# A change to a kernel

A Trainium2 kernel in raw Bass. Each change is traced through the code before it is run; then its result is given, and at the end why.

## The inputs

From the reference program:

~~~python
kernel_name = 'mk_lm_tower_d2_tok_ids256_r4_ddc9a3'
~~~

The reference program's inputs, by name, type and shape:

~~~text
x: int32 [32, 512]
L0_tok_token_W: float32 [128, 64]
L0_tok_pe: float32 [128, 64]
L0_attn_Wq: float32 [64, 64]
L0_attn_Wk: float32 [64, 64]
L0_ffn_route_id: int32 [64]
L0_ffn_Wi: float32 [128, 64]
L0_ffn_bi: float32 [128]
L0_ffn_Wr: float32 [2, 16, 128, 128]
L0_ffn_br: float32 [2, 16, 128]
L0_ffn_Ws: float32 [2, 1, 128, 128]
L0_ffn_bs: float32 [2, 1, 128]
L0_ffn_Wo: float32 [64, 128]
L0_ffn_bo: float32 [64]
L1_attn_Wq: float32 [64, 64]
L1_attn_bq: float32 [64]
L1_attn_Wk: float32 [64, 64]
L1_attn_bk: float32 [64]
L1_attn_Wv: float32 [64, 64]
L1_attn_bv: float32 [64]
L1_attn_Wo: float32 [64, 64]
L1_attn_bo: float32 [64]
L1_ffn_Wg: float32 [64, 8]
L1_ffn_bg: float32 [8]
L1_ffn_W1: float32 [8, 64, 128]
L1_ffn_b1: float32 [8, 128]
L1_ffn_W2: float32 [8, 128, 64]
L1_ffn_b2: float32 [8, 64]
~~~

## The kernel

This version passes the check below. Parts that the changes do not touch are left out, as marked.

~~~python
from contextlib import ExitStack
import numpy as np
import concourse.bass as bass
from concourse import mybir
F32 = mybir.dt.float32
F32R = mybir.dt.float32r
BF16 = mybir.dt.bfloat16
I32 = mybir.dt.int32
ALU = mybir.AluOpType
ACT = mybir.ActivationFunctionType
AX = mybir.AxisListType.X
P = 128
NSEQ, SEQ, D = 32, 512, 64
NT = SEQ // P
HID = 128
NEXP0, NLAY0 = 16, 2
NEXP1, TOPK = 8, 2
VOCAB = 128
SEP_ID, PAD_ID = 13, 1
EPS = 1e-5
HOTS = 4
PARTS = 3
# ... lines 23 to 29 stand in the diff
UP = (2, 3, 4, 7)
BACK = D + 2
WIDE = NEXP1 * HID
SCALE = D ** -0.5
GROUP = SEQ * NSEQ // 64
NG = SEQ // GROUP
WROW = HID + 1
NONE, TAKEN = -3e38, 3e38
OFF = -(2.0 ** 100)
HEAD = [("tok", D), ("pe", HOTS * D), ("iota", 1), ("row", 1), ("ident", P), ("sel", NSEQ), ("mod", NT)]
PLAIN = [("wx", WIDE + HID + NEXP1), ("ct", P),
         ("wq0", P), ("wk0", P), ("wq1", P), ("wk1", P), ("wv", P), ("wo1", D + 1),
         ("cq0", 1), ("ck0", 1), ("cq1", 1), ("ck1", 1), ("cv", 1),
         ("c0", 2 * (D + 1)), ("b2", D), ("w2", NEXP1 * D),
         ("wo0", D), ("bo0", 1), ("ws", NLAY0 * WROW)]
def columns():
    at, n = {}, 0
    for name, width in HEAD + PLAIN:
        at[name] = (n, n + width)
        n += width
    return at, n
# ... lines 51 to 60 stand in the diff
        self.x2_ready = sem(f"{tag}_x2_ready")
        self.h_done = sem(f"{tag}_h_done")
class AttentionSignals(NormSignals):
    def __init__(self, sem, tag):
        super().__init__(sem, tag)
        self.q_ps = sem(f"{tag}_q_ps")
        self.qh_ready = sem(f"{tag}_qh_ready")
        self.ql_ready = sem(f"{tag}_ql_ready")
        self.s_ps = sem(f"{tag}_s_ps")
        self.max_ready = sem(f"{tag}_max_ready")
        self.m_ps = sem(f"{tag}_m_ps")
        self.m_ready = sem(f"{tag}_m_ready")
        self.st_ps = sem(f"{tag}_st_ps")
# ... lines 74 to 104 left out
def sweep(eng, body, start=0, first=4, last=NSEQ - 6):
    for i in range(start, first):
        body(i, i % 2)
    with eng.Fori(first // 2, last // 2) as pair:
        body(pair * 2, 0)
        body(pair * 2 + 1, 1)
    for i in range(last, NSEQ):
        body(i, i % 2)
def sweep4(eng, body, first=4, last=NSEQ - 8):
    for i in range(first):
        body(i, i % 2, i % 4)
    with eng.Fori(first // 4, last // 4) as four:
        for k in range(4):
            body(four * 4 + k, k % 2, k)
    for i in range(last, NSEQ):
        body(i, i % 2, i % 4)
def known(i):
    return isinstance(i, int)
def has(i):
    return not known(i) or i < NSEQ
def tower_kernel(nc, tokens, route, pack, experts, out):
    at, width = columns()
    n_head = at[HEAD[-1][0]][1]
    with ExitStack() as ctx:
        def sb(name, shape, dt=F32):
            return ctx.enter_context(nc.sbuf_tensor(name, shape, dt))
        def ps(name):
            return ctx.enter_context(nc.psum_tensor(name, [P, 512], F32))
        def sem(name):
            return ctx.enter_context(nc.semaphore(name))
        H = sb("H", [P, NSEQ, NT, D])
# ... lines 136 to 138 left out
        WR = sb("WR", [P, 2, NG, NLAY0 * WROW])
        WS = sb("WS", [P, NLAY0 * WROW])
        WC = sb("WC", [P, 2, NG, NLAY0 * WROW])
        AH = sb("AH", [P, 2, P], F32R)
        AL = sb("AL", [P, 2, P], F32R)
        R1 = sb("R1", [P, 2 * (D + 1)])
        GHL = sb("GHL", [P, 2 * NEXP1], F32R)
        T3 = sb("T3", [P, 1 + HOTS, PARTS, D], BF16)
        rest = sb("rest", [P, 1 + HOTS, D])
        SELB = sb("SELB", [P, NSEQ], BF16)
        SELP = sb("SELP", [P, NSEQ, NSEQ], BF16)
        IDX = sb("IDX", [P, NT, P], BF16)
        PDX = sb("PDX", [P, NT, P], BF16)
# ... lines 152 to 158 stand in the diff
        pad = sb("pad", [P, NT * NSEQ])
        carry = sb("carry", [P, NT * NSEQ])
        skip = sb("skip", [P, NT * NSEQ])
        kept = sb("kept", [P, NT * NSEQ])
        inner = sb("inner", [P, NT * NSEQ])
        run = sb("run", [P, NT * NSEQ])
        pos = sb("pos1", [P, NT * NSEQ])
        idn = sb("idn", [P, NSEQ * NT], BF16)
# ... lines 167 to 176 stand in the diff
        K2 = sb("K2", [P, 2, SEQ], F32R)
        QH = sb("QH", [P, 2, SEQ], F32R)
        Q2 = sb("Q2", [P, 2, SEQ], F32R)
        PT = sb("PT", [P, 2, NT, SEQ])
        nmax = sb("nmax", [P, 2, NT], F32R)
        rec = sb("rec", [P, NT])
        ON = sb("ON", [P, NT, D])
        OT = sb("OT", [P, 2, HALF])
        F0 = sb("F0", [P, 2, SEQ])
        F1 = sb("F1", [P, 2, SEQ])
        F2 = sb("F2", [P, 2, SEQ])
        G = PT[:, :, :, :].rearrange("p a t n -> p (a t) n")
        g16 = sb("g16", [P, NT, 2 * NEXP1])
        top = sb("top", [P, NT, NEXP1])
        took = sb("took", [P, NT, 2 * NEXP1])
        MK = sb("MK", [P, NT, P], BF16)
        bank = [ps(f"bank{k}") for k in range(8)]
        def w(name, rows=P):
            a, b = at[name]
            return W[0:rows, a:b]
        def f32(ap):
            return ap.bitcast(F32)
        def hb(i):
            return H[:, bass.ds(i, 1), :, :].rearrange("p a t d -> p (a t) d")
        def over(ap, n):
            return ap.unsqueeze(2).to_broadcast([P, NT, n])
        tok_in, head_in, pack_in, route_in = sem("tok_in"), sem("head_in"), sem("pack_in"), sem("route_in")
        high_set, low_set, centred = sem("high_set"), sem("low_set"), sem("centred")
        routed_in = [sem("routed_in0"), sem("routed_in1")]
        stored, early_set = sem("stored"), sem("early_set")
        ids_turned, pos_turned, idx_ready, pdx_ready = (
# ... lines 208 to 214 stand in the diff
        oh_ready, op_ready, emb_ready, h0_ready = sem("oh_ready"), sem("op_ready"), sem("emb_ready"), sem("h0_ready")
        a0, a1 = AttentionSignals(sem, "a0"), AttentionSignals(sem, "a1")
        f0, f1 = RoutedSignals(sem, "f0"), MixtureSignals(sem, "f1")
        block = ctx.enter_context(nc.Block())
        @block.sync
        def _(sp):
            sp.dma_start(tk[:, :].rearrange("p (s t) -> p s t", t=NT),
                         tokens.rearrange("s (p t) -> p s t", t=NT)).then_inc(tok_in, 16)
            sp.dma_start(W[:, 0:n_head], pack[:, 0:n_head]).then_inc(head_in, 16)
            step = -(-(width - n_head) // PIECES)
            for a in range(n_head, width, step):
                b = min(a + step, width)
                sp.dma_start(W[:, a:b], pack[:, a:b]).then_inc(pack_in, 16)
            sp.dma_start(route_sb[:, :], route).then_inc(route_in, 16)
            def load_experts(i, par):
                if not known(i) or i >= 2:
                    sp.wait_ge(f0.wc_ready, i - 1)
                for g in range(NG):
                    expert = sp.value_load(route_sb[0:1, bass.ds(i * NG + g, 1)], min_val=0, max_val=NEXP0 - 1)
                    sp.dma_start(WR[:, par, g, :],
                                 experts[bass.ds(expert, 1), :, :].rearrange("a p n -> p (a n)"))\
                        .then_inc(routed_in[par], 16)
            sp.wait_ge(route_in, 16)
            sweep(sp, load_experts)
            out_rows = out.rearrange("b (p t) d -> p b (t d)", t=NT)
            def store(i, par):
                sp.wait_ge(f1.h_done, i + 1)
                sp.dma_start(out_rows[:, bass.ds(i, 1), :],
                             H[:, bass.ds(i, 1), :, :].rearrange("p a t d -> p a (t d)")).then_inc(stored, 16)
            sweep(sp, store)
            sp.wait_ge(stored, 16 * NSEQ)
        @block.gpsimd
# ... lines 247 to 307 stand in the diff
            norms(f1, a1, None, 3)
        @block.scalar
        def _(act):
            sc_ = nc.scalar
            def embed(i):
                act.wait_ge(emb_ready, i + 1)
                sc_.activation(hb(i), bank[6 + i % 2][:, 0:NT * D].rearrange("p (t d) -> p t d", t=NT),
                               ACT.Copy).then_inc(h0_ready, 1)
            act.wait_ge(head_in, 16)
            sc_.activation(IB[:, :], w("ident"), ACT.Copy).then_inc(early_set, 1)
            sc_.activation(SELB[:, :], w("sel"), ACT.Copy).then_inc(early_set, 1)
            sc_.activation(SELP[:, :, :], w("sel").unsqueeze(2).to_broadcast([P, NSEQ, NSEQ]),
# ... lines 320 to 333 left out
            sc_.activation(WL[D:P, 0:WIDE].rearrange("p (e n) -> p e n", e=NEXP1),
                           w("ident")[D:P, D:D + NEXP1].unsqueeze(2).to_broadcast([P - D, NEXP1, HID]),
                           ACT.Copy, scale=-OFF).then_inc(high_set, 1)
            for i in range(EARLY + HIGHS + 2, NSEQ - 2):
                embed(i)
            def evac_x(s, i, par):
                act.wait_ge(s.xt_ready, i + 1)
                if (s is a0 or s is a1) and (not known(i) or i >= 2):
                    act.wait_ge(s.st_ps, i * NT - 4)
                elif s is f0 and known(i) and i < 2:
                    act.wait_ge(a0.st_ps, (NSEQ - 1 + i) * NT)
                elif s is f1 and known(i) and i < 2:
                    act.wait_ge(a1.st_ps, (NSEQ - 1 + i) * NT)
                sc_.activation(X2[:, par, :], bank[0][:, :], ACT.Copy).then_inc(s.x2_ready, 1)
            def evac_x_on(s, after, i, par):
                if has(i):
                    evac_x(s, i, par)
                else:
                    evac_x(after, i - NSEQ, par)
            def evac_o(s, before, src, i, par):
                if s is f1:
# ... lines 355 to 359 left out
                elif before is not None:
                    act.wait_ge(before.back_ps, NSEQ - 1 + i)
                if s is f0:
                    ins = sc_.activation(OT[:, par, :], src[:, 0:HALF], ACT.Identity, bias=w("bo0"))
                else:
                    ins = sc_.activation(OT[:, par, :], src[:, 0:HALF], ACT.Copy)
                ins.then_inc(s.ot_ready, 1)
            def attention(s, before, after, layer, meanwhile):
                def evac_q(i, par):
                    act.wait_ge(s.q_ps, i + 1)
                    sc_.activation(QH[:, par, :], bank[1][:, :], ACT.Copy).then_inc(s.qh_ready, 1)
                if before is None:
                    evac_x(s, 0, 0)
                    for i in range(NSEQ - 2, NSEQ):
                        embed(i)
                evac_q(0, 0)
                if before is None:
                    evac_x(s, 1, 1)
                def body(i, par):
                    if not known(i) or i >= 1:
                        evac_o(s, before, bank[6], i - 1, 1 - par)
                    act.wait_ge(s.m_ps, i + 1)
                    act.wait_ge(s.ql_ready, i + 1)
                    sc_.activation(Q2[0:1, par, :], bank[7][0:1, :], ACT.Copy).then_inc(s.m_ready, 1)
                    if has(i + 1):
                        evac_q(i + 1, 1 - par)
                    for kt in range(NT):
                        act.wait_ge(s.st_ps, i * NT + (kt + 1))
                        if kt == 0 and (not known(i) or i >= 2):
                            act.wait_ge(s.o_ps, i - 1)
                        sc_.activation(PT[:, par, kt, :], bank[4 + kt % 2][:, :], ACT.Exp,
                                       scale=SCALE).then_inc(s.e_ready, 1)
                    evac_x_on(s, after, i + 2, par)
                sweep(act, body)
                meanwhile()
                evac_o(s, before, bank[6], NSEQ - 1, 1)
# ... lines 396 to 398 left out
            attention(a0, None, f0, 0, lambda: ffn0_in(0, 0))
            def ffn0(i, par):
                evac_x_on(f0, a1, i + 2, par)
                if has(i + 1):
                    ffn0_in(i + 1, 1 - par)
                if not known(i) or i >= 2:
                    evac_o(f0, a0, bank[4], i - 2, par)
                act.wait_ge(f0.l0_ps, i + 1)
                act.wait_ge(f0.wc_ready, i + 1)
                for g in range(NG):
                    ins = sc_.activation(group(F1[:, par, :], g), group(bank[2][:, :], g), ACT.Relu,
                                         bias=WC[:, par, g, HID:HID + 1])
                ins.then_inc(f0.h1_ready, 1)
# ... lines 412 to 414 left out
            evac_o(f0, a0, bank[4], NSEQ - 2, 0)
            evac_o(f0, a0, bank[4], NSEQ - 1, 1)
            attention(a1, f0, f1, 1, lambda: None)
# ... lines 418 to 429 left out
            def ffn1(i, par):
                for e in range(4):
                    gelu(i, e)
                if not known(i) or i >= 1:
                    evac_o(f1, a1, bank[6 - par], i - 1, 1 - par)
                for e in range(4, NEXP1):
                    gelu(i, e)
                if has(i + 1):
                    masks(i + 1, 1 - par)
                if has(i + 2):
                    evac_x(f1, i + 2, par)
            sweep(act, ffn1)
            evac_o(f1, a1, bank[6], NSEQ - 1, 1)
        @block.vector
        def _(dve):
            v = nc.vector
            count = [0]
            def link(ins):
                count[0] += 1
                ins.then_inc(dve_chain, 1)
                dve.wait_ge(dve_chain, count[0])
            def blocks(dst, src):
                return v.tensor_tensor(dst[:, :, :], src[:, 0:P].unsqueeze(1).to_broadcast([P, NT, P]),
                                       over(w("mod"), P), ALU.mult)
# ... lines 454 to 459 left out
            count[0] += 1
            dve.wait_ge(dve_chain, count[0])
# ... lines 462 to 467 left out
            link(v.tensor_tensor_scan(carry[:, :], pad[:, :], sep[:, :], 0.0, ALU.mult, ALU.max))
            link(v.tensor_tensor(skip[:, 1:], pad[:, 1:], carry[:, :-1], ALU.mult))
            dve.wait_ge(ids_turned, 1)
            blocks(IDX, bank[0]).then_inc(idx_ready, 1)
            link(v.tensor_scalar(kept[:, :], skip[:, :], -1.0, 1.0, ALU.mult, ALU.add))
            link(v.tensor_tensor_scan(run[:, :], inner[:, :], kept[:, :], 0.0, ALU.mult, ALU.add))
            link(v.scalar_tensor_tensor(pos[:, :], skip[:, :], -2.0 * NSEQ, run[:, :], ALU.mult, ALU.add))
            v.tensor_scalar(posn[:, :].rearrange("p (s t) -> p s t", t=NT), by_step(pos[:, :]), -1.0, None,
                            ALU.add).then_inc(pos_ready, 1)
# ... lines 477 to 480 left out
            link(v.tensor_tensor(rest[:, :, :], tables, T3[:, :, 0, :], ALU.subtract))
            link(v.tensor_copy(T3[:, :, 1, :], rest[:, :, :]))
            v.tensor_tensor(T3[:, :, 2, :], rest[:, :, :], T3[:, :, 1, :], ALU.subtract).then_inc(parts_ready, 1)
            def one_hots(i):
                if i % HOTS == 0:
                    q = i // HOTS
                    dve.wait_ge(pos_spread, q + 1)
                    if q >= 2:
                        dve.wait_ge(emb_ready, i - HOTS)
                    v.tensor_scalar(OP[:, q % 2, :], bank[4][:, :], w("row"), None, ALU.is_equal).then_inc(op_ready, 1)
                dve.wait_ge(ids_spread, i + 1)
                if i >= HOTS:
                    dve.wait_ge(emb_ready, i - HOTS + 1)
                v.tensor_scalar(OH[:, i % HOTS, :], bank[2 + i % 2][:, :], w("iota"), None,
# ... lines 495 to 519 stand in the diff
                                          ("wk1", "ck1", D), ("wv", "cv", D + 1)):
                    kept_ = w(name, rows).rearrange("p (a d) -> p a d", a=2)[:, :, 1:D]
                    v.tensor_scalar(kept_, kept_, w(first, rows), None, ALU.subtract).then_inc(centred, 1)
            def products():
                dve.wait_ge(fused_ready, 1)
                dve.wait_ge(consts_set, CONSTS)
                v.tensor_copy(WS[:, :], w("ws"))
                v.tensor_copy(AH[:, 0, :], bank[0][:, 0:P])
                v.tensor_copy(R1[0:D, 0:D + 1], bank[5][0:D, 0:D + 1])
                v.tensor_copy(R1[D:P, D + 1:2 * D + 2], bank[5][D:P, 0:D + 1])
                link(v.tensor_copy(AH[:, 1, :], bank[1][:, 0:P]))
                for l in range(NLAY0):
                    v.tensor_tensor(WS[:, l * WROW:l * WROW + HID], WS[:, l * WROW:l * WROW + HID],
                                    w("ident"), ALU.add)
                v.tensor_tensor(AL[:, 0, :], bank[0][:, 0:P], f32(AH[:, 0, :]), ALU.subtract)
                v.tensor_tensor(AL[:, 1, :], bank[1][:, 0:P], f32(AH[:, 1, :]), ALU.subtract).then_inc(prod_read, 1)
            def low_weights():
                dve.wait_ge(high_set, HIGHS)
                lows = [(WL[0:D, 0:SEQ], bank[0][0:D, :], WH[0:D, 0:SEQ]),
                        (WL[0:D, SEQ:WIDE], bank[1][0:D, :], WH[0:D, SEQ:WIDE]),
                        (WL[:, WIDE:WIDE + HID], bank[5][:, 0:HID], WH[:, WIDE:WIDE + HID]),
                        (GHL[:, NEXP1:2 * NEXP1], bank[5][:, HID:HID + NEXP1], GHL[:, 0:NEXP1])]
                for low, full, high in lows:
                    v.tensor_tensor(low, full, f32(high), ALU.subtract).then_inc(low_set, 1)
            for i in range(NSEQ):
                one_hots(i)
                if i == CENTRE:
                    centre_weights()
                if i == LOWER:
                    low_weights()
                if i == FUSED:
# ... lines 551 to 568 stand in the diff
                                    ALU.subtract).then_inc(s.ql_ready, 1)
                def maxima(i, par, tiles):
                    for t in tiles:
                        dve.wait_ge(s.s_ps, i * NT + (t + 1))
                        v.tensor_reduce(nmax[:, par, t:t + 1], bank[2 + t % 2][:, :], axis=AX, op=ALU.max,
                                        negate=True).then_inc(s.max_ready, 1)
                def finish(i, par):
                    o = bank[7][:, 0:NT * BACK].rearrange("p (t d) -> p t d", t=NT)
                    dve.wait_ge(s.back_ps, i + 1)
                    c = base + i * 2
                    v.reciprocal(rec[:, :], o[:, :, D]).then_inc(dve_chain, 1)
                    dve.wait_ge(dve_chain, c + 1)
                    v.tensor_tensor(ON[:, :, :], o[:, :, 0:D], over(rec[:, :], D), ALU.mult).then_inc(dve_chain, 1)
                    dve.wait_ge(dve_chain, c + 2)
                    v.tensor_tensor(hb(i), hb(i), ON[:, :, :], ALU.add).then_inc(s.h_done, 1)
                low_parts(0, 0)
                maxima(0, 0, range(NT))
                def body(i, par):
                    if has(i + 1):
                        low_parts(i + 1, 1 - par)
# ... lines 589 to 598 stand in the diff
            dve.wait_ge(h0_ready, NSEQ)
            def experts_of(i, par):
                if not known(i) or i >= 2:
                    dve.wait_ge(f0.l1_ps, i - 1)
                    dve.wait_ge(f0.h1_ready, i - 1)
                    dve.wait_ge(f0.h2_ready, i - 1)
                dve.wait_ge(routed_in[par], i * (8 * NG) + (16 - 8 * par) * NG)
# ... lines 606 to 612 stand in the diff
            def layer1(i, par):
                dve.wait_ge(f0.l1_ps, i + 1)
                for g in range(NG):
                    ins = v.tensor_scalar(group(F2[:, par, :], g), group(bank[3][:, :], g),
                                          WC[:, par, g, WROW + HID:WROW + HID + 1], 0.0, ALU.add, ALU.max)
                ins.then_inc(f0.h2_ready, 1)
            def add_back(s, i):
                dve.wait_ge(s.back_ps, i + 1)
                src = bank[0] if s is f1 else bank[7]
                v.tensor_tensor(hb(i), hb(i), src[:, 0:NT * D].rearrange("p (t d) -> p t d", t=NT),
                                ALU.add).then_inc(s.h_done, 1)
# ... lines 624 to 633 stand in the diff
            add_back(f0, NSEQ - 3)
            layer1(NSEQ - 1, 1)
            add_back(f0, NSEQ - 2)
            add_back(f0, NSEQ - 1)
            GATE = 2 * NT + 3
            v.memset(g16[:, :, :], NONE).then_inc(gate_chain, 1)
            dve.wait_ge(gate_chain, 1)
            def gate_sum(i):
                c = 1 + i * GATE
                dve.wait_ge(f1.g_ps, i + 1)
                if not known(i) or i >= 1:
                    dve.wait_ge(gate_chain, c)
                v.tensor_reduce(g16[:, :, 0:NEXP1],
                                bank[1][:, 0:NT * 2 * NEXP1].rearrange("p (t a e) -> p t e a", t=NT, a=2),
                                axis=AX, op=ALU.add).then_inc(gate_chain, 1)
            def gate_sort(i, meanwhile):
                dve.wait_ge(gate_chain, 1 + i * GATE + 1)
                meanwhile()
                for t in range(NT):
                    v.max(top[:, t, :], g16[:, t, 0:NEXP1]).then_inc(gate_chain, 1)
            def gate_choose(i, meanwhile):
                c = 1 + i * GATE
                dve.wait_ge(gate_chain, c + 1 + NT)
                v.memset(top[:, :, TOPK:], NONE).then_inc(gate_chain, 1)
                dve.wait_ge(gate_chain, c + 2 + NT)
                meanwhile()
                for t in range(NT):
                    v.match_replace(took[:, t, :], top[:, t, :], g16[:, t, :], TAKEN).then_inc(gate_chain, 1)
            def gate_masks(i):
# ... lines 663 to 666 left out
                v.tensor_scalar(MK[:, :, D:D + NEXP1], took[:, :, 0:NEXP1], TAKEN / 2, -1.0,
                                ALU.is_lt, ALU.mult).then_inc(gate_chain, 1)
                v.tensor_scalar(MK[:, :, D + NEXP1:D + 2 * NEXP1], took[:, :, 0:NEXP1], TAKEN / 2, None,
                                ALU.is_gt).then_inc(f1.mk_ready, 1)
            def copy_xh(i, par):
                dve.wait_ge(f1.x2_ready, i + 1)
                if not known(i) or i >= 2:
                    dve.wait_ge(f1.b2_ps, i - 1)
                    dve.wait_ge(f1.u_ps, i * NEXP1 - NEXP1)
                v.tensor_copy(K2[0:D, par, :], f32(X2[0:D, par, :])).then_inc(f1.xh_ready, 1)
            def first_gate():
                copy_xh(0, 0)
                gate_sum(0)
# ... lines 680 to 695 stand in the diff
        def _(pe):
            mm = nc.tensor.matmul
            pe.wait_ge(consts_set, CONSTS)
            pe.wait_ge(early_set, 2)
            pe.wait_ge(ids_ready, 1)
            mm(bank[0][:, 0:P], idn[:, :], IB[:, :], start=True, stop=True).then_inc(ids_turned, 1)
            def spread_ids(i):
                if i >= 2:
                    pe.wait_ge(oh_ready, i - 1)
                mm(bank[2 + i % 2][:, :], SELB[:, i:i + 1].to_broadcast([P, P]),
                   IDX[:, :, :].rearrange("k t p -> k (t p)"), start=True, stop=True).then_inc(ids_spread, 1)
            def spread_pos(q):
                if q >= 1:
# ... lines 709 to 711 left out
                mm(bank[4][:, :], SELP[:, q * HOTS:(q + 1) * HOTS, :].rearrange("k s j -> k (s j)"),
# ... lines 713 to 717 left out
            mm(bank[1][:, 0:P], posn[:, :], IB[:, :], start=True, stop=True).then_inc(pos_turned, 1)
# ... lines 719 to 721 left out
            def embed(i):
# ... lines 723 to 727 left out
                for t in range(NT):
                    o = bank[6 + i % 2][:, t * D:(t + 1) * D]
                    cols = slice(t * P, (t + 1) * P)
                    for k in range(PARTS):
                        mm(o, OH[:, member, cols], T3[:, 0, k, :], start=(k == 0), stop=False)
                    for k in range(PARTS):
                        last = mm(o, OP[:, q % 2, cols], T3[:, 1 + member, k, :], start=False, stop=(k == PARTS - 1))
                last.then_inc(emb_ready, 1)
# ... lines 736 to 739 left out
            def plain_products():
# ... lines 741 to 744 left out
                mm(bank[0][:, :], w("ct", D + 1), W[0:D + 1, a:a + SEQ], start=True, stop=True)
                mm(bank[1][:, :], w("ct", D + 1), W[0:D + 1, a + SEQ:a + WIDE], start=True, stop=True)
                mm(bank[5][:, 0:HID + NEXP1], w("ct", D + 1), W[0:D + 1, a + WIDE:a + WIDE + HID + NEXP1],
                   start=True, stop=True).then_inc(prod_ready, 1)
            def fused_products():
# ... lines 750 to 752 left out
                mm(bank[0][:, 0:P], w("wq0", D), w("wk0", D), start=True, stop=True)
                mm(bank[1][:, 0:P], w("wq1", D), w("wk1", D), start=True, stop=True)
                mm(bank[5][:, 0:D + 1], w("wv", D + 1), w("wo1", D + 1), start=True, stop=True)\
                    .then_inc(fused_ready, 1)
            def turn(s, i, par):
                pe.wait_ge(s.xs_ready, i + 1)
                for t in range(NT):
                    last = nc.tensor.transpose(bank[0][:, t * P:(t + 1) * P], f32(XS[:, par, t, :]), w("ident"))
                last.then_inc(s.xt_ready, 1)
            def turn_on(s, after, i, par):
                if has(i):
                    turn(s, i, par)
                    return
                if i > NSEQ:
                    pe.wait_ge(after.x2_ready, i - NSEQ)
                else:
                    pe.wait_ge(s.x2_ready, NSEQ)
                turn(after, i - NSEQ, par)
            def turn_back(s, before, i, par):
# ... lines 772 to 774 left out
                elif before is not None:
                    pe.wait_ge(before.h_done, NSEQ)
                if s is a0 or s is a1:
                    back = w("c0") if s is a0 else R1[:, :]
                    o = bank[7][:, 0:NT * BACK].rearrange("p (h j c) -> p j h c", h=2, c=BACK)
                    for j in range(2):
                        last = mm(o[:, j, :, 0:D + 1], OT[:, par, j * P:(j + 1) * P],
                                  back.rearrange("p (h c) -> p h c", h=2), start=True, stop=True)
                else:
                    if s is f1:
                        pe.wait_ge(f1.x2_ready, i + 3 if has(i + 2) else NSEQ)
                    o = bank[0 if s is f1 else 7][:, 0:NT * D].rearrange("p (h j d) -> p j h d", h=2, d=D)
                    for j in range(2):
                        last = nc.tensor.transpose(o[:, j, :, :], OT[:, par, j * P:(j + 1) * P], w("ident"))
                last.then_inc(s.back_ps, 1)
            def attention(s, before, after, layer, meanwhile, rest_before=None):
                def project(i, par):
# ... lines 792 to 794 left out
                    mm(bank[1][:, :], AH[:, layer, :], X2[:, par, :], start=True, stop=False)
                    mm(bank[1][:, :], AL[:, layer, :], X2[:, par, :], start=False, stop=True).then_inc(s.q_ps, 1)
                def scores_for_max(i, par, t):
                    if t == 0:
                        pe.wait_ge(s.qh_ready, i + 1)
                    if t >= 2:
                        pe.wait_ge(s.max_ready, i * NT + (t - 1))
                    elif not known(i) or i >= 1:
                        pe.wait_ge(s.max_ready, i * NT + (t - 1))
                    mm(bank[2 + t % 2][:, :], QH[:, par, t * P:(t + 1) * P], X2[:, par, :],
                       start=True, stop=True).then_inc(s.s_ps, 1)
                def spread_max(i, par):
                    pe.wait_ge(s.max_ready, i * NT + NT)
                    if known(i) and i == 0:
                        pe.wait_ge(h0_ready if before is None else before.h_done, NSEQ)
                    if not known(i) or i >= 1:
                        pe.wait_ge(s.m_ready, i)
# ... lines 812 to 818 stand in the diff
                    if kt == 0:
                        pe.wait_ge(s.m_ready, i + 1)
                    if kt >= 2 or not known(i) or i >= 1:
                        pe.wait_ge(s.e_ready, i * NT + (kt - 1))
                    cols = slice(kt * P, (kt + 1) * P)
                    o = bank[4 + kt % 2][:, :]
                    mm(o, X2[:, par, cols], QH[:, par, :], start=True, stop=False)
                    mm(o, X2[:, par, cols], Q2[:, par, :], start=False, stop=True).then_inc(s.st_ps, 1)
                def values(i, par, lane, kt):
                    pe.wait_ge(s.e_ready, i * NT + (kt + 1))
                    if kt == 0 and (not known(i) or i >= 1):
                        pe.wait_ge(s.ot_ready, i)
                    for h in range(2):
                        last = mm(bank[6][h * D:(h + 1) * D, 0:HALF], XN[:, lane, kt, :],
                                  PT[:, par, kt, h * HALF:(h + 1) * HALF], start=(kt == 0), stop=(kt == NT - 1))
                    if kt == NT - 1:
                        last.then_inc(s.o_ps, 1)
                if before is not None:
                    pe.wait_ge(before.h0_ready, NSEQ)
                    pe.wait_ge(before.h1_ready, NSEQ)
                    pe.wait_ge(before.h2_ready, NSEQ)
                project(0, 0)
                if before is None:
# ... lines 842 to 846 left out
                def body(i, par, lane):
                    spread_max(i, par)
                    if has(i + 1):
                        project(i + 1, 1 - par)
                    turn_on(s, after, i + 2, par)
                    scores(i, par, 0)
                    scores(i, par, 1)
                    if has(i + 1):
                        scores_for_max(i + 1, 1 - par, 0)
                    if not known(i) or i >= 1:
                        turn_back(s, before, i - 1, 1 - par)
                    scores(i, par, 2)
                    if has(i + 1):
                        scores_for_max(i + 1, 1 - par, 1)
                    scores(i, par, 3)
                    if has(i + 1):
                        scores_for_max(i + 1, 1 - par, 2)
                        scores_for_max(i + 1, 1 - par, 3)
                    if not has(i + 1):
                        pe.wait_ge(s.ql_ready, NSEQ)
                        meanwhile()
                    for kt in range(NT):
                        values(i, par, lane, kt)
                sweep4(pe, body)
                turn_back(s, before, NSEQ - 1, 1)
            for i in range(NSEQ):
# ... lines 873 to 877 left out
                if i == NSEQ - 4:
                    pe.wait_ge(prod_read, 1)
                    turn(a0, 0, 0)
# ... lines 881 to 883 left out
            def enter0(i, par):
# ... lines 885 to 887 left out
                mm(bank[1][:, :], WH[:, WIDE:WIDE + HID], X2[:, par, :], start=True, stop=False)
                mm(bank[1][:, :], WL[:, WIDE:WIDE + HID], X2[:, par, :], start=False, stop=True).then_inc(f0.wi_ps, 1)
            def routed(i, par, l):
# ... lines 891 to 900 left out
                for g in range(NG):
                    last = mm(group(dst[:, :], g), WC[:, par, g, l * WROW:l * WROW + HID],
                              group(src[:, par, :], g), start=True, stop=True)
                last.then_inc(done, 1)
            def leave0(i, par):
# ... lines 906 to 908 left out
                for h in range(2):
                    last = mm(bank[4][h * D:(h + 1) * D, 0:HALF], w("wo0"), F2[:, par, h * HALF:(h + 1) * HALF],
                              start=True, stop=True)
                last.then_inc(f0.o_ps, 1)
            attention(a0, None, f0, 0, lambda: enter0(0, 0))
            pe.wait_ge(a0.max_ready, NSEQ * NT)
            pe.wait_ge(a0.e_ready, NSEQ * NT)
            def ffn0(i, par):
                if has(i + 2):
                    pe.wait_ge(f0.x2_ready, i + 2)
                turn_on(f0, a1, i + 2, par)
                if has(i + 1):
# ... lines 921 to 923 left out
                if not known(i) or i >= 3:
                    turn_back(f0, a0, i - 3, 1 - par)
# ... lines 926 to 929 left out
            turn_back(f0, a0, NSEQ - 3, 1)
            leave0(NSEQ - 2, 0)
            routed(NSEQ - 1, 1, 1)
            turn_back(f0, a0, NSEQ - 2, 0)
            def last_turns():
                leave0(NSEQ - 1, 1)
                turn_back(f0, a0, NSEQ - 1, 1)
                pe.wait_ge(f0.ot_ready, NSEQ)
            def gate_scores(i, par):
# ... lines 939 to 941 left out
                for t in range(NT):
                    last = mm(bank[1][:, t * 2 * NEXP1:(t + 1) * 2 * NEXP1], X2[:, par, t * P:(t + 1) * P],
                              GHL[:, :], start=True, stop=True)
                last.then_inc(f1.g_ps, 1)
            def turn_masks(i, par):
                pe.wait_ge(f1.mk_ready, i + 1)
                for t in range(NT):
                    last = mm(bank[1][:, t * P:(t + 1) * P], MK[:, t, :], IB[:, :], start=True, stop=True)
                last.then_inc(f1.mt_ps, 1)
            def up(i, par, e):
# ... lines 952 to 956 left out
                elif not known(i) or i >= 1:
                    pe.wait_ge(f1.gelu_ready, i * NEXP1 + (e - 3))
                elif e == 3:
                    pe.wait_ge(a1.h_done, NSEQ)
                a = e * HID
                o = bank[UP[e % 4]][:, :]
                mm(o, WH[:, a:a + HID], X2[:, par, :], start=True, stop=False)
                mm(o, WL[0:D + 2 * NEXP1, a:a + HID], K2[0:D + 2 * NEXP1, par, :], start=False, stop=True)\
                    .then_inc(f1.u_ps, 1)
            def down_bias(i, par):
# ... lines 967 to 969 left out
                for h in range(2):
                    last = mm(bank[5 + par][h * D:(h + 1) * D, 0:HALF], w("b2", rows),
                              f32(K2[0:rows, par, h * HALF:(h + 1) * HALF]), start=True, stop=False)
                last.then_inc(f1.b2_ps, 1)
            w2 = w("w2").rearrange("p (e d) -> p e d", e=NEXP1)
            def down(i, par, e):
                pe.wait_ge(f1.gelu_ready, i * NEXP1 + (e + 1))
                for h in range(2):
                    last = mm(bank[5 + par][h * D:(h + 1) * D, 0:HALF], w2[:, e, :],
                              G[:, e, h * HALF:(h + 1) * HALF], start=False, stop=(e == NEXP1 - 1))
                last.then_inc(f1.down_ps, 1)
            attention(a1, f0, f1, 1, lambda: gate_scores(0, 0), last_turns)
            pe.wait_ge(a1.max_ready, NSEQ * NT)
            pe.wait_ge(a1.e_ready, NSEQ * NT)
            turn_masks(0, 0)
            pe.wait_ge(a1.ot_ready, NSEQ)
            def ffn1(i, par):
                for e in range(4):
                    up(i, par, e)
                if has(i + 1):
# ... lines 990 to 995 left out
                if has(i + 1):
                    turn_masks(i + 1, 1 - par)
                if not known(i) or i >= 1:
                    turn_back(f1, a1, i - 1, 1 - par)
# ... lines 1000 to 1002 left out
                if has(i + 2):
# ... lines 1004 to 1010 left out
            turn_back(f1, a1, NSEQ - 1, 1)
# ... lines 1012 to 1093 left out
~~~

## The check

Each version is built for the chip and then run in the instruction-level simulator with its race detector on. The run must end, and the outputs must be finite and agree with the reference within bounds. A version can fail by a data race, a semaphore race, a deadlock, NaN or inf, wrong values, a read of memory that it has not written, or a refusal by the build. The simulator fills memory that was never written with NaN and refuses most reads of bytes that still belong to an earlier tile.

## Change 1, to the kernel above

~~~diff
--- before.py
+++ after.py
@@ -23,7 +23,7 @@
 PIECES = 6
 EARLY = 8
 CENTRE, LOWER, FUSE, FUSED, NORM = 8, 15, 17, 20, 24
-CONSTS = 7
+CONSTS = 6
 HIGHS, LOWS = 5, 4
 FIXED = 5
 HALF = SEQ // 2
@@ -51,10 +51,9 @@
 class NormSignals:
     def __init__(self, sem, tag):
         self.xh_done = sem(f"{tag}_xh_done")
-        self.sqsum_ready = sem(f"{tag}_sqsum_ready")
-        self.sum_ready = sem(f"{tag}_sum_ready")
+        self.stats_ready = sem(f"{tag}_stats_ready")
+        self.pair_ready = sem(f"{tag}_pair_ready")
         self.xc_ready = sem(f"{tag}_xc_ready")
-        self.sq_ready = sem(f"{tag}_sq_ready")
         self.var_ready = sem(f"{tag}_var_ready")
         self.xs_ready = sem(f"{tag}_xs_ready")
         self.xt_ready = sem(f"{tag}_xt_ready")
@@ -152,7 +151,7 @@
         IR = sb("IR", [P, P], F32R)
         IB = sb("IB", [P, P], BF16)
         half = sb("half", [P, NT])
-        ninv = sb("ninv", [P, NT])
+        rstd = sb("rstd", [P, NT])
         route_sb = sb("route_sb", [1, NSEQ * NG], I32)
         tk = sb("tk", [P, NSEQ * NT], I32)
         sep = sb("sep", [P, NT * NSEQ])
@@ -167,10 +166,10 @@
         posn = sb("posn", [P, NSEQ * NT], BF16)
         OH = sb("OH", [P, HOTS, SEQ], BF16)
         OP = sb("OP", [P, 2, SEQ], BF16)
-        stat = sb("stat", [P, 2, 4, NT])
-        var = sb("var", [P, NT])
-        XC = sb("XC", [P, 2, NT, D])
-        SQ = sb("SQ", [P, NT, D])
+        ST = sb("ST", [P, 2, NT, 6])
+        VE = sb("VE", [P, 2, NT])
+        MV = sb("MV", [P, 2, NT, 2])
+        XC = sb("XC", [P, NT, D])
         XN = sb("XN", [P, 4, NT, D])
         XS = sb("XS", [P, 2, NT, 2 * D], F32R)
         X2 = sb("X2", [P, 2, SEQ], F32R)
@@ -208,7 +207,7 @@
             sem("ids_turned"), sem("pos_turned"), sem("idx_ready"), sem("pdx_ready"))
         ids_spread, pos_spread = sem("ids_spread"), sem("pos_spread")
         dve_chain, gate_chain = sem("dve_chain"), sem("gate_chain")
-        mean_done, sigma_done, xn_done = sem("mean_done"), sem("sigma_done"), sem("xn_done")
+        sigma_done, xn_done = sem("sigma_done"), sem("xn_done")
         consts_set, ids_ready, pos_ready, parts_ready, prod_ready, fused_ready, prod_read = (
             sem("consts_set"), sem("ids_ready"), sem("pos_ready"), sem("parts_ready"), sem("prod_ready"),
             sem("fused_ready"), sem("prod_read"))
@@ -247,61 +246,45 @@
         def _(pool):
             pl = nc.gpsimd
             pl.memset(half[:, :], -0.5).then_inc(consts_set, 1)
-            pl.memset(ninv[:, :], -1.0 / D).then_inc(consts_set, 1)
             pl.memset(MK[:, :, :], 0.0).then_inc(consts_set, 1)
             pl.memset(XN[:, :, :, 0:1], 1.0).then_inc(consts_set, 1)
             pl.memset(f32(XS[:, :, :, 0:1]), 1.0).then_inc(consts_set, 1)
             pl.memset(f32(XS[:, :, :, D:D + 1]), 0.0).then_inc(consts_set, 1)
             pl.memset(R1[:, :], 0.0).then_inc(consts_set, 1)
             pool.wait_ge(consts_set, CONSTS)
-            def norm_centre(s, before, phase, i, par):
-                pool.wait_ge(s.sum_ready, i + 1)
-                pl.tensor_tensor(stat[:, par, 1, :], stat[:, par, 0, :], ninv[:, :], ALU.mult).then_inc(mean_done, 1)
-                pool.wait_ge(mean_done, phase * NSEQ + i + 1)
-                if not known(i) or i >= 2:
-                    pool.wait_ge(s.var_ready, i - 1)
-                elif before is not None:
-                    pool.wait_ge(before.var_ready, NSEQ - 1 + i)
-                pl.tensor_tensor(XC[:, par, :, :], hb(i), over(stat[:, par, 1, :], D), ALU.add)\
-                    .then_inc(s.xc_ready, 1)
-            def norm_scale(s, before, phase, i, par, lane):
+            def norm(s, before, phase, i, par, lane):
                 pool.wait_ge(s.var_ready, i + 1)
-                pl.tensor_tensor(stat[:, par, 3, :], stat[:, par, 2, :], half[:, :], ALU.pow).then_inc(sigma_done, 1)
+                pl.tensor_tensor(rstd[:, :], VE[:, par, :], half[:, :], ALU.pow).then_inc(sigma_done, 1)
+                pl.tensor_tensor(XC[:, :, 1:D], H[:, bass.ds(i, 1), :, 1:D].rearrange("p a t d -> p (a t) d"),
+                                 over(MV[:, par, :, 0], D - 1), ALU.subtract).then_inc(s.xc_ready, 1)
                 pool.wait_ge(sigma_done, phase * NSEQ + i + 1)
+                pool.wait_ge(s.xc_ready, i + 1)
                 if (s is a0 or s is a1) and (not known(i) or i >= 4):
                     pool.wait_ge(s.o_ps, i - 3)
                 elif (before is a0 or before is a1) and known(i) and i < 4:
                     pool.wait_ge(before.o_ps, NSEQ - 3 + i)
-                scale = over(stat[:, par, 3, :], D - 1)
-                pl.tensor_tensor(XN[:, lane, :, 1:D], XC[:, par, :, 1:D], scale, ALU.mult).then_inc(xn_done, 1)
+                scale = over(rstd[:, :], D - 1)
+                pl.tensor_tensor(XN[:, lane, :, 1:D], XC[:, :, 1:D], scale, ALU.mult).then_inc(xn_done, 1)
                 if not known(i) or i >= 2:
                     pool.wait_ge(s.xt_ready, i - 1)
                 elif before is not None:
                     pool.wait_ge(before.xt_ready, NSEQ - 1 + i)
-                pl.tensor_tensor(XS[:, par, :, 1:D], XC[:, par, :, 1:D], scale, ALU.mult).then_inc(s.xh_done, 1)
+                pl.tensor_tensor(XS[:, par, :, 1:D], XC[:, :, 1:D], scale, ALU.mult).then_inc(s.xh_done, 1)
                 pool.wait_ge(xn_done, phase * NSEQ + i + 1)
                 pool.wait_ge(s.xh_done, i + 1)
                 pl.tensor_tensor(XS[:, par, :, D + 1:2 * D], XN[:, lane, :, 1:D], f32(XS[:, par, :, 1:D]),
                                  ALU.subtract).then_inc(s.xs_ready, 1)
-            def centre_on(s, before, after, phase, i, par):
+            def norm_on(s, before, after, phase, i, par, lane):
                 if has(i):
-                    norm_centre(s, before, phase, i, par)
+                    norm(s, before, phase, i, par, lane)
                 elif after is not None:
-                    norm_centre(after, s, phase + 1, i - NSEQ, par)
-            def scale_on(s, before, after, phase, i, par, lane):
-                if has(i):
-                    norm_scale(s, before, phase, i, par, lane)
-                elif after is not None:
-                    norm_scale(after, s, phase + 1, i - NSEQ, par, lane)
+                    norm(after, s, phase + 1, i - NSEQ, par, lane)
             def norms(s, before, after, phase):
                 def body(i, par, lane):
-                    centre_on(s, before, after, phase, i + 4, par)
-                    scale_on(s, before, after, phase, i + 3, 1 - par, (lane + 3) % 4)
+                    norm_on(s, before, after, phase, i + 3, 1 - par, (lane + 3) % 4)
                 sweep4(pool, body)
-            norm_centre(a0, None, 0, 0, 0)
             for i in range(3):
-                norm_centre(a0, None, 0, i + 1, 1 - i % 2)
-                norm_scale(a0, None, 0, i, i % 2, i)
+                norm(a0, None, 0, i, i % 2, i)
             norms(a0, None, f0, 0)
             norms(f0, a0, a1, 1)
             norms(a1, f0, f1, 2)
@@ -495,25 +478,26 @@
                                 ALU.is_equal).then_inc(oh_ready, 1)
             dve.wait_ge(pos_turned, 1)
             blocks(PDX, bank[1]).then_inc(pdx_ready, 1)
-            def norm_sum(s, i, par):
-                v.tensor_reduce(stat[:, par, 0, :], hb(i), axis=AX, op=ALU.add).then_inc(s.sum_ready, 1)
-            def norm_squares(s, i, par):
-                dve.wait_ge(s.xc_ready, i + 1)
-                v.tensor_tensor(SQ[:, :, :], XC[:, par, :, :], XC[:, par, :, :], ALU.mult).then_inc(s.sq_ready, 1)
-                dve.wait_ge(s.sq_ready, i + 1)
-                v.tensor_reduce(var[:, :], SQ[:, :, :], axis=AX, op=ALU.add).then_inc(s.sqsum_ready, 1)
-                dve.wait_ge(s.sqsum_ready, i + 1)
-                v.tensor_scalar(stat[:, par, 2, :], var[:, :], 1.0 / D, EPS, ALU.mult, ALU.add)\
-                    .then_inc(s.var_ready, 1)
+            def moments(s, i, par):
+                for t in range(NT):
+                    ins = v.bn_stats(ST[:, par, t, :], H[:, bass.ds(i, 1), t, :].rearrange("p a d -> p (a d)"))
+                ins.then_inc(s.stats_ready, 1)
+            def moments_end(s, before, i, par):
+                dve.wait_ge(s.stats_ready, i + 1)
+                if not known(i) or i >= 2:
+                    dve.wait_ge(s.xc_ready, i - 1)
+                elif before is not None:
+                    dve.wait_ge(before.xc_ready, NSEQ - 1 + i)
+                v.memset(VE[:, par, :], EPS)
+                for t in range(NT):
+                    ins = v.bn_aggr(MV[:, par, t, :], ST[:, par, t, :])
+                ins.then_inc(s.pair_ready, 1)
+                dve.wait_ge(s.pair_ready, i + 1)
+                v.tensor_tensor(VE[:, par, :], VE[:, par, :], MV[:, par, :, 1], ALU.add).then_inc(s.var_ready, 1)
             def first_norms(s, i):
-                par = i % 2
                 dve.wait_ge(h0_ready, i + 1)
-                norm_sum(s, i, par)
-                if i >= 1:
-                    norm_squares(s, i - 1, 1 - par)
-                if i == 3:
-                    norm_sum(s, 4, 0)
-                    norm_squares(s, 3, 1)
+                moments(s, i, i % 2)
+                moments_end(s, None, i, i % 2)
             def centre_weights():
                 dve.wait_ge(pack_in, 16 * PIECES)
                 for name, first, rows in (("wq0", "cq0", D), ("wk0", "ck0", D), ("wq1", "cq1", D),
@@ -551,18 +535,18 @@
                     products()
                 if NORM <= i < NORM + 8 and i % 2 == 0:
                     first_norms(a0, (i - NORM) // 2)
-            def sum_on(s, after, i, par):
+            def moments_on(s, after, i, par):
                 if has(i):
-                    norm_sum(s, i, par)
+                    moments(s, i, par)
                 elif after is not None:
                     dve.wait_ge(s.h_done, i - NSEQ + 1)
-                    norm_sum(after, i - NSEQ, par)
-            def squares_on(s, after, i, par):
+                    moments(after, i - NSEQ, par)
+            def moments_end_on(s, before, after, i, par):
                 if has(i):
-                    norm_squares(s, i, par)
+                    moments_end(s, before, i, par)
                 elif after is not None:
-                    norm_squares(after, i - NSEQ, par)
-            def attention(s, after, base, meanwhile):
+                    moments_end(after, s, i - NSEQ, par)
+            def attention(s, before, after, base, meanwhile):
                 def low_parts(i, par):
                     dve.wait_ge(s.qh_ready, i + 1)
                     v.tensor_tensor(Q2[:, par, :], bank[1][:, :], f32(QH[:, par, :]),
@@ -589,10 +573,10 @@
                         maxima(i + 1, 1 - par, range(2))
                     if not known(i) or i >= 1:
                         finish(i - 1, 1 - par)
+                    moments_on(s, after, i + 4, par)
                     if has(i + 1):
                         maxima(i + 1, 1 - par, range(2, NT))
-                    squares_on(s, after, i + 4, par)
-                    sum_on(s, after, i + 5, 1 - par)
+                    moments_end_on(s, before, after, i + 4, par)
                 sweep(dve, body)
                 meanwhile()
                 finish(NSEQ - 1, 1)
@@ -606,7 +590,7 @@
                 for g in range(NG):
                     ins = v.tensor_tensor(WC[:, par, g, :], WR[:, par, g, :], WS[:, :], ALU.add)
                 ins.then_inc(f0.wc_ready, 1)
-            attention(a0, f0, count[0], lambda: experts_of(0, 0))
+            attention(a0, None, f0, count[0], lambda: experts_of(0, 0))
             base = count[0] + 2 * NSEQ
             def group(ap, g):
                 return ap.rearrange("k (t g p) -> k g t p", t=NT, g=NG)[:, g, :, :]
@@ -624,10 +608,10 @@
             def ffn0(i, par):
                 if not known(i) or i >= 3:
                     add_back(f0, i - 3)
-                sum_on(f0, a1, i + 5, 1 - par)
+                moments_on(f0, a1, i + 4, par)
                 if not known(i) or i >= 1:
                     layer1(i - 1, 1 - par)
-                squares_on(f0, a1, i + 4, par)
+                moments_end_on(f0, a0, a1, i + 4, par)
                 if has(i + 1):
                     experts_of(i + 1, 1 - par)
             sweep(dve, ffn0)
@@ -680,16 +664,16 @@
                 gate_sort(0, lambda: None)
                 gate_choose(0, lambda: None)
                 gate_masks(0)
-            attention(a1, f1, base, first_gate)
+            attention(a1, f0, f1, base, first_gate)
             def ffn1(i, par):
                 if has(i + 1):
                     gate_sum(i + 1)
                     gate_sort(i + 1, lambda: copy_xh(i + 1, 1 - par))
-                    gate_choose(i + 1, lambda: sum_on(f1, None, i + 5, 1 - par))
+                    gate_choose(i + 1, lambda: moments_on(f1, None, i + 4, par))
                     gate_masks(i + 1)
                 if not known(i) or i >= 1:
                     add_back(f1, i - 1)
-                squares_on(f1, None, i + 4, par)
+                moments_end_on(f1, a1, None, i + 4, par)
             sweep(dve, ffn1)
             add_back(f1, NSEQ - 1)
         @block.tensor
@@ -812,7 +796,7 @@
                     if not known(i) or i >= 2:
                         pe.wait_ge(s.h_done, i - 1)
                     for t in range(NT):
-                        last = mm(bank[7][0:1, t * P:(t + 1) * P], nmax[:, par, t:t + 1],
+                        last = mm(bank[7][:, t * P:(t + 1) * P], nmax[:, par, t:t + 1].to_broadcast([P, P]),
                                   IR[:, :], start=True, stop=True)
                     last.then_inc(s.m_ps, 1)
                 def scores(i, par, kt):
~~~

### Trace

1. The diff in its order.
   - `CONSTS` goes from 7 to 6.
   - `NormSignals` loses `sqsum_ready`, `sum_ready` and `sq_ready`, and gains `stats_ready` and `pair_ready`.
   - `ninv` becomes `rstd` [P, NT].
   - `stat`, `var` and `SQ` go. `ST` [P,2,4,6], `VE` [P,2,4] and `MV` [P,2,4,2] arrive. `XC` drops from two slots to one.
   - `mean_done` goes.
   - Pool: one memset goes, and `norm_centre` and `norm_scale` merge into `norm`.
   - DVE: `moments` and `moments_end` replace the sum and squares functions. Their call sites move to index `i + 4`, and `attention` gains `before`.
   - PE: `spread_max` writes all 128 partitions of bank 7 from a broadcast `nmax`.

2. Constants. The remaining memsets are `half`, `MK`, `XN`, `XS` column 0, `XS` column D and `R1`: six increments, and `CONSTS = 6`. Is anything left with no writer? `rstd` is written by the `pow` before its reads, and `VE` by a memset. Per partition the new tiles take 192 + 32 + 64 bytes, while `XC` gives back 1024 and `SQ` 1024, so space shrinks. The counts agree.

3. Numbers. `bn_stats` takes `H[:, ds(i,1), t, :]` as [P,64] and writes six values; `bn_aggr` turns them into mean and variance in `MV[..., 0]` and `MV[..., 1]`. `VE` is EPS plus variance, and `pow` with -0.5 gives the reciprocal deviation. The old path added minus the mean; the new one subtracts `MV[:, par, :, 0]`, the same value. `XC` is written only in columns 1:D, and both readers use `XC[:, :, 1:D]`, so the unwritten column 0 is never read. Shapes are [P,4,63] on every side. All these operands are fp32 in SBUF (`XS` is F32R), which Pool and VectorE can reach.

4. DVE internal order. Does the add read `VE` before the memset lands? The memset has no increment, but the last `bn_aggr` behind it increments `pair_ready`, and `dve.wait_ge(s.pair_ready, i + 1)` precedes the add. The Trainium skill's TensorE page states that VectorE's queue is strict FIFO, and `products` relies on the same shape: an uncounted copy to `WS`, a linked copy, then a read of `WS`. `bn_aggr` reads `ST` after `stats_ready`. `ST[par]` is rewritten two trips later, after the earlier `pair_ready` wait. These hazards are closed.

5. Pool against DVE on `VE` and `MV`. For i = 4, `moments_end` waits `xc_ready >= 3`, so the XC subtraction of norm 2, the last reader of `MV[:, 0]`, is complete. Could `pow` of norm 2 still be reading `VE[:, 0, :]`? It stands before that subtraction on Pool with no wait between. The GPSIMD page warns that Pool instructions form no barrier between cores; but each core finishes its share of `pow` before starting its share of the subtraction, and completion requires all eight cores. So completed subtraction covers `pow`. At the seam, f0 index 0 waits `a0.xc_ready >= 31` and index 1 waits 32, which are norms 30 and 31. Index 2 waits `f0.xc_ready >= 1`. The slots match.

6. Single `XC` and `rstd`. Norm i+1 overwrites both. The previous norm waited `xn_done` and `xh_done`, whose operations are the only readers, before its last subtraction, and that one reads only `XN` and `XS`. Inside a norm, `sigma_done` and `xc_ready` are both awaited before the multiplications. `sigma_done` and `xn_done` gain one per norm, in phase order, so `phase * NSEQ + i + 1` holds. Both single buffers are protected.

7. `H`. Pool now reads `H[i]` after `var_ready`. The DVE has by then read the row through `h0_ready` (32 before attention, by the printed `dve.wait_ge(h0_ready, NSEQ)`) or its own `h_done`. Could `finish(i)` overwrite the row during the Pool read? `finish(i)` waits `back_ps`, which depends on `X2` made from `XS`, made after the `xc_ready` wait. `add_back` has the same chain. At the seam, body 28 asks `h_done >= 1` and body 31 asks 4; `finish(27)` and `finish(30)` are already issued. For index 4 of f0, with no wait of its own, `finish(4)` lies far behind later chain waits. No overlap follows.

8. Trips. Pool runs norms 0, 1, 2, then body i runs i+3; bodies 29 to 31 run the next phase's 0 to 2, on lanes 0 to 2. DVE does moments 0 to 3 in `first_norms`, then i+4; bodies 28 to 31 give the next phase's 0 to 3. The dynamic loops reach Pool index 26 and DVE index 29, both under 32. In `ffn1`, moments sit under `has(i + 1)`, true for every i up to 27, which covers index 31. Every index is served once.

9. Deadlock? During embedding, `moments_end(a0, 3)` needs `xc_ready >= 2`, norm 1, which has no PE wait before it. Norm 2 stops on `xt_ready >= 1`, but only after its subtraction. PE supplies that at `NSEQ - 4`. In body 10, `moments_end` 14 needs norm 12's subtraction, which needs norm 11 finished: `o_ps >= 8` and `xt_ready >= 10`, from PE bodies 7 and 7. Those need DVE body 7 at the latest. In body 31, f0 index 3 needs norm 1 of f0, behind `a0.o_ps >= 29`, from PE body 28. PE body 28 needs no DVE work past body 28. No cycle is present, and this is looser than the old `xc_ready >= i + 1`.

10. `spread_max`. The stationary `nmax[:, par, t:t+1].to_broadcast([P, P])` and moving `IR` give every row the same 128 values, so row 0, which ScalarE copies into `Q2[0:1]`, is unchanged. A step-0 stationary already appears with `SELB`. Four 128-column outputs fill 512 fp32, one bank. Does the wider write collide in the other quadrants? Trip 10 waits `m_ready >= 10` and `h_done >= 9`, so `finish(8)` has read the output of `turn_back(8)`, the last earlier user. `turn_back(9)` follows `scores(10, ., 0)`, which waits `m_ready >= 11`. Trip 0 waits all of `h0_ready`, or `before.h_done`, at 32. After a1, `up` at e = 3 waits `a1.h_done` 32. The PSUM page makes collisions a matter of bank and quadrant, and these waits order the whole bank. Each matmul sets start, so nothing accumulates.

11. Weighing. No fault was found. The riskiest new access is the memset of `VE[:, par, :]` against Pool's `pow` of two trips earlier, closed by `dve.wait_ge(s.xc_ready, i - 1)` with per-core order on Pool. What remains open is whether the builder takes the `bn_stats` and `bn_aggr` forms, and no printed line speaks against them. The forecast is a pass.

Verdict before the run: it passes the check (chance of passing: 85 in 100).

### Result

The version passed the check. It also gave the right result on a Trainium2 chip.

## Why change 1 passed

A near version read memory that it had not written, or went out of bounds:

~~~text
RuntimeError: Attempt to read data for sbuf tensor half (id: 25) accessed memory that's uninitialized
~~~

From that version to this one:

~~~diff
--- before.py
+++ after.py
@@ -24,5 +24,5 @@
 EARLY = 8
 CENTRE, LOWER, FUSE, FUSED, NORM = 8, 15, 17, 20, 24
-CONSTS = 5
+CONSTS = 6
 HIGHS, LOWS = 5, 4
 FIXED = 5
@@ -246,4 +246,5 @@
         def _(pool):
             pl = nc.gpsimd
+            pl.memset(half[:, :], -0.5).then_inc(consts_set, 1)
             pl.memset(MK[:, :, :], 0.0).then_inc(consts_set, 1)
             pl.memset(XN[:, :, :, 0:1], 1.0).then_inc(consts_set, 1)
@@ -488,10 +489,10 @@
                 elif before is not None:
                     dve.wait_ge(before.xc_ready, NSEQ - 1 + i)
-                dve.wait_ge(consts_set, CONSTS)
+                v.memset(VE[:, par, :], EPS)
                 for t in range(NT):
                     ins = v.bn_aggr(MV[:, par, t, :], ST[:, par, t, :])
                 ins.then_inc(s.pair_ready, 1)
                 dve.wait_ge(s.pair_ready, i + 1)
-                v.tensor_scalar(VE[:, par, :], MV[:, par, :, 1], EPS, None, ALU.add).then_inc(s.var_ready, 1)
+                v.tensor_tensor(VE[:, par, :], VE[:, par, :], MV[:, par, :, 1], ALU.add).then_inc(s.var_ready, 1)
             def first_norms(s, i):
                 dve.wait_ge(h0_ready, i + 1)
~~~

The change rebuilds the norm around `bn_stats` and `bn_aggr`, and Pool still raises `VE` to the power held in `half`. That exponent is where the near version breaks: `pl.tensor_tensor(rstd[:, :], VE[:, par, :], half[:, :], ALU.pow)` needs every byte of `half` written. One line does that, `pl.memset(half[:, :], -0.5).then_inc(consts_set, 1)`, and `pool.wait_ge(consts_set, CONSTS)` stands before the first norm. Six memsets increment `consts_set`, and `CONSTS = 6`.

The near version lacks that memset and has `CONSTS = 5`, so its count still balances and no wait on `consts_set` hangs. The simulator then stops with "sbuf tensor half (id: 25) accessed memory that's uninitialized". The rule is the checker's: most reads of memory never written are refused, those of a `tensor_tensor` operand among them. The message names the tensor but not the reading instruction; the `pow` is likely, being the only reader among the printed lines.

The other new accesses are ordered too. `VE` and `MV` are rewritten two trips later, after `dve.wait_ge(s.xc_ready, i - 1)`. That wait covers Pool's subtraction and, with each core working in order on its own partitions, the `pow` before it. The single `XC` and `rstd` are rewritten only after the `xn_done` and `xh_done` waits.

The trace in hindsight. The forecast was right. Step 2 counted six memsets against `CONSTS = 6` and listed `half` among them, which is the point the near version fails on; it did not trace `half` to the `pow` that reads it, though step 3 gives that `pow` its -0.5. Step 5 closed the reuse of `VE` and `MV`.

Step 7 is right that `finish(27)` and `finish(30)` are already issued when bodies 28 and 31 ask for `h_done` 1 and 4, so those waits can be met; but issue is not completion, and the H read at the seam is covered by `dve.wait_ge(s.h_done, i - NSEQ + 1)`, beside the earlier chain waits.

Step 9 rests partly on left-out PE lines. The open doubt of step 11, whether the build takes `bn_stats` and `bn_aggr` in these forms, is settled by the pass and, for the chip, by the chip run.

To carry over. When a norm is rewritten and its setup memsets are recounted, trace each constant operand that remains, such as the exponent of a `pow`, to the line that fills it: a count that matches its wait does not show that the right tiles were written.
